# A change to a kernel

A Trainium2 kernel in raw Bass. Each change is traced through the code before it is run; then its result is given, and at the end why.

## The inputs

From the reference program:

~~~python
kernel_name = 'mk_seq_preln_d2_jaxref_r8_2e0dbc'
~~~

The reference program's inputs, by name, type and shape:

~~~text
L0_attn_x: float32 [4, 1024, 128]
L0_attn_Wq: float32 [128, 128]
L0_attn_bq: float32 [128]
L0_attn_Wk: float32 [128, 128]
L0_attn_bk: float32 [128]
L0_attn_Wv: float32 [128, 128]
L0_attn_bv: float32 [128]
L0_attn_Wo: float32 [128, 128]
L0_attn_bo: float32 [128]
L0_ffn_Wr: float32 [128, 8]
L0_ffn_br: float32 [8]
L0_ffn_W1: float32 [8, 128, 128]
L0_ffn_b1: float32 [8, 128]
L0_ffn_W2: float32 [8, 128, 128]
L0_ffn_b2: float32 [8, 128]
L1_attn_Wq: float32 [128, 128]
L1_attn_Wk: float32 [128, 128]
L1_ffn_weight: float32 [128, 128]
L1_ffn_disha: float32 [64, 128]
~~~

## The kernel

This version passes the check below. Parts that the changes do not touch are left out, as marked.

~~~python
from collections import deque
from contextlib import ExitStack
import numpy as np
import concourse.bass as bass
from concourse import mybir
F32 = mybir.dt.float32
BF16 = mybir.dt.bfloat16
U32 = mybir.dt.uint32
ALU = mybir.AluOpType
ACT = mybir.ActivationFunctionType
AX = mybir.AxisListType
P = 128
B, S, D = 4, 1024, 128
H, HD = 16, 8
E, CAP = 8, B * S // 8
TILES = B * S // P
CH = 4
CW = CH * P
CHUNKS = TILES // CH
EPS = 1e-5
GH = 4
NG = B * H // GH
KB = S // P
QC = S // CW
NPROD = 6
Q_PART = (0, 1, 2, 0, 1, 0)
K_PART = (0, 0, 0, 1, 1, 2)
BIASROWS, MAXROWS = 6, 2
AROWS = NPROD * HD + BIASROWS
# ... lines 30 to 36 stand in the diff
    return (np.ascontiguousarray(a, np.float32).view(np.uint32) & np.uint32(0xFFFF0000)).view(np.float32)
def constants():
    pos = np.arange(S) - S // 2
    slopes = np.power(np.float32(2.0 ** (-8.0 / H)), np.arange(1, H + 1, dtype=np.float32)).astype(np.float32)
    s0 = top(slopes)
    s1 = top(slopes - s0)
    s2 = top(slopes - s0 - s1)
    krows = np.ones((BIASROWS + MAXROWS, S), np.float32)
    qrows = np.zeros((2, BIASROWS, GH, QC, 2, CW), np.float32)
# ... lines 46 to 51 left out
    r, k = np.arange(P)[:, None] % 64, np.arange(P)[None, :]
    idm = np.stack([r + 64 * a == k for a in range(2)], 1)
    after = np.stack([np.where(k > r + 64 * a, FILL, 0.0) for a in range(2)], 1)
    ahead = np.stack([np.where(r + 64 * a > k, FILL, 0.0) for a in range(2)], 1)
    at = np.arange(P) % 32
    sel = np.zeros((H, CHUNKS, CHUNKS, P), np.float32)
# ... lines 58 to 64 stand in the diff
        "c_identb": bf16_bits(np.eye(P)),
        "c_masks": bf16_bits(np.stack([idm, after, ahead], 1).reshape(P, 6 * P)),
        "c_ident": np.eye(P, dtype=np.float32),
        "c_sel": sel.reshape(P, CHUNKS * P),
# ... lines 69 to 75 stand in the diff
def attention_units():
    out = []
    for slot, c in enumerate(range(QC - 1, -1, -1)):
        last = CH * (c + 1)
        mixed = [kb for pair in zip(range(last // 2), range(last - 1, last // 2 - 1, -1)) for kb in pair]
        for kb in mixed:
            d = kb - CH * c
            q0 = P * max(d, 0)
            out.append((slot, c, kb, q0, CW - q0, d >= 0))
    return out
def max_units():
    out = []
    for slot, c in enumerate(range(QC - 1, -1, -1)):
        for t in range(CH * c, CH * c + CH):
            for kc in range(c + 1):
                w = min(CW, P * (t + 1) - CW * kc)
                for pairs in ([(0, 1)] if 2 * w <= CW else [(0,), (1,)]):
                    out.append((slot, t, kc, w, pairs))
    return out
UNITS = attention_units()
NU = len(UNITS)
FIRST = [min(u for u in range(NU) if UNITS[u][0] == s) for s in range(QC)]
# ... lines 98 to 100 left out
NM = len(MAXUNITS)
# ... lines 102 to 105 left out
VGROUP = 1
def exp_items(u):
    return [(u, BOTH)] if 2 * UNITS[u][4] <= CW else [(u, PAIR), (u, NEAR), (u, FAR)]
# ... lines 109 to 111 left out
    slot, t, kc, w, pairs = MAXUNITS[k]
# ... lines 113 to 115 left out
def plan():
    SEM, DRAIN, COPY, CUT, HOP, MASK = 60, 170, 260, 500, 2600, 660
# ... lines 118 to 127 left out
    while s_todo or a_todo or v_todo or t_todo:
        ways = []
        if s_todo:
            n, u, heads = s_todo[0]
            g, slot = n * NU + u, UNITS[u][0]
            if (n, slot) in rows_end and (g < NPROBS or g - NPROBS in pv_end):
# ... lines 134 to 143 left out
                banks = range(head, head + len(heads))
                ready = max([ring_free[i] for i in banks] + [rows_end[n, slot] if u in FIRST else 0])
# ... lines 146 to 150 left out
        if v_todo:
            n, u = v_todo[0]
            if (n, u + VGROUP - 1) in probs_done:
                ready = max(probs_done[n, u + i] for i in range(VGROUP))
                if u in FIRST:
                    ready = max(ready, o_end.get(n * QC + UNITS[u][0] - 1, 0))
# ... lines 157 to 162 left out
        if kind == "S":
            n, u, heads = s_todo.popleft()
            g, w = n * NU + u, UNITS[u][4]
            banks = range(head, head + len(heads))
# ... lines 167 to 181 left out
        elif kind == "A":
# ... lines 183 to 193 left out
        elif kind == "V":
# ... lines 195 to 206 left out
        else:
# ... lines 208 to 215 left out
            rows_end[n, slot] = act + HOP
    return order, exps_end, turn_use
ORDER, EXPS_END, TURN = plan()
def build(nc, x, Wq, bq, Wk, bk, Wv, bv, Wo, bo, Wr, br, W1, b1, W2, b2, W1q, W1k, Wf, disha, consts, out):
    ctx = ExitStack()
    with ctx:
        def sb(name, shape, dt=F32):
            return ctx.enter_context(nc.sbuf_tensor(name, shape, dt))
        def sem(name):
            return ctx.enter_context(nc.semaphore(name))
        bank2 = [ctx.enter_context(nc.psum_tensor(f"bank2_{i}", [P, 2 * CW], F32)) for i in range(2)]
        ring = ctx.enter_context(nc.psum_tensor("ring", [P, RING * CW], F32))
        sums = ctx.enter_context(nc.psum_tensor("sums", [P, CW], F32))
        half = [bank2[0][:, 0:CW], bank2[0][:, CW:2 * CW], bank2[1][:, 0:CW], bank2[1][:, CW:2 * CW]]
        b0, b1_, b2_ = (ring[:, CW * i:CW * i + CW] for i in range(RING))
        b3 = sums[:, :]
        q_dram = nc.dram_tensor("q_rows", (NG, 2, 2, NPROD, HD, S), BF16).ap()
# ... lines 233 to 239 stand in the diff
        half_pow = sb("half_pow", [P, TILES // 2])
        wq, wk, wv = sb("wq", [P, D]), sb("wk", [P, D]), sb("wv", [P, D])
        bqc, bkc = sb("bqc", [P, 1]), sb("bkc", [P, 1])
# ... lines 243 to 249 stand in the diff
            w1=sb("w1", [P, E, D]), w2=sb("w2", [P, E, D]), b1c=sb("b1c", [P, E]), b2b=sb("b2b", [P, E, D]),
            w1q=sb("w1q", [P, D]), w1k=sb("w1k", [P, D]), wf=sb("wf", [P, D]), dis=sb("dis", [P, D]))
        ot = sb("sums_in", [P, B, S])
        den = sb("denominators", [P, B, P])
        wts_in, xb_ready, bob_in = sem("wts_in"), sem("xb_ready"), sem("bob_in")
        o_in = [sem(f"o_in{b}") for b in range(B)]
        rden_ready = sem("rden_ready")
        def load_later_weights(queue):
            loads = [(w["wo"][H * d:H * d + H, :], Wo.rearrange("(h d) n -> d h n", d=HD)[d]) for d in range(HD)]
            loads += [(w["wr"][:, :], Wr), (w["brb"][:, :], br.partition_broadcast(P)), (w["rank"][:, :], consts["c_rank"]),
                      (w["sel"][:, :, :].rearrange("p c m -> p (c m)"), consts["c_sel"]),
                      (w["incl"][:, :], consts["c_incl"].bitcast(BF16)), (w["ones"][:, :], consts["c_ones"].bitcast(BF16)),
                      (w["samet"][:, :], consts["c_samet"]),
# ... lines 263 to 266 left out
            loads += [(w["dis"][rd * i:rd * i + rd, :], disha) for i in range(D // rd)]
            for dst, src in loads:
                queue.dma_start(dst, src).then_inc(wts_in, 16)
            queue.dma_start(w["b1c"][:, :], b1.rearrange("e f -> f e"), allow_slow_non_contiguous=True).then_inc(wts_in, 16)
        NLATER = HD + 13 + D // disha.shape[0] + 1
        def load_sums(sp, b):
            groups = slice(b * H // GH, (b + 1) * H // GH)
            sp.dma_start(ot[:, b, :], o_dram[groups, :, 0:HD].rearrange("g i r s -> r (g i) s")).then_inc(o_in[b], 16)
            sp.dma_start(den[:, b, :],
                         o_dram[groups, :, HD].rearrange("g i (j q) -> (g i) j q", q=P)).then_inc(o_in[b], 16)
# ... lines 277 to 283 stand in the diff
        def asb(name, shape, dt=F32):
            return att.enter_context(nc.sbuf_tensor(name, shape, dt))
        NBUF = H // GH
        v_all = asb("v_all", [P, NG, KB, GH, HD + 1])
        q_op = asb("q_operand", [P, NBUF, QC, 2, CW], BF16)
        k_op = asb("k_operand", [P, NBUF, 2, S], BF16)
        parts_out = [sem(f"parts_out{b}") for b in range(B)]
        NSTORE = 2 * 2 * NPROD
        NLOAD = 2 * (QC + 1)
        op_in = [sem(f"op_in{i}") for i in range(NBUF)]
        rows_in = sem("rows_in")
        NCONST = 6
        def load_operands(sp, n):
# ... lines 297 to 299 left out
            for h in range(2):
                rows = slice(64 * h, 64 * h + HD * NPROD)
                for c in range(QC):
                    sp.dma_start(q_op[rows, buf, c, :, :],
                                 q_dram[n, h, :, :, :, CW * c:CW * c + CW].rearrange("j p d s -> (p d) j s")).then_inc(op_in[buf], 16)
                sp.dma_start(k_op[rows, buf, :, :],
                             k_dram[n, h].rearrange("j p d s -> (p d) j s")).then_inc(op_in[buf], 16)
        with att:
            probs = asb("probs", [P, NPROBS, 2, 2, CW])
            xn = ot[:, :, :].rearrange("p b (u d) -> p (b u) d", d=D)
            stats = asb("stats0", [P, B, KB, 6])
            mv = asb("mv0", [P, B, KB, 2])
            ve = asb("ve0", [P, B, KB])
            rs = asb("rs0", [P, B, KB])
            nt = asb("nt0", [P, 2, KB])
            nm = asb("nm0", [P, B, KB])
            full, rest, xt = probs[:, 0], probs[:, 1], probs[:, 2, 0]
            late = (rows[:, :, :].rearrange("p u f -> p (u f)")[:, 0:3 * S].bitcast(BF16)
                    .rearrange("p (z a f) -> p z a f", z=2, a=3))
            parts = [asb(f"qk_parts{b}", [P, 2, 3, S], BF16) for b in range(B - 1)] + [late]
            bsc = asb("bsc", [P, 2])
            norm_in, var_ready, pow_ready, xn_ready = sem("norm_chain"), sem("var_ready"), sem("pow_ready"), sem("xn_ready")
            xt_psum, xt_ready, qk_psum, v_psum = sem("xt_psum"), sem("xt_ready"), sem("qk_psum"), sem("v_psum")
            bias_ready, hi_ready, parts_ready = sem("bias_ready"), sem("hi_ready"), sem("parts_ready")
            mid_ready, v_ready, ones_ready = sem("mid_ready"), sem("v_ready"), sem("ones_ready")
            half_ready = sem("half_ready")
            NW = 4
            NB = 3
            bias_in, xn_by_act, moments_ready = (sem(n) for n in ("bias_in", "xn_by_act", "moments_ready"))
            ON_DVE = KB // CH
# ... lines 330 to 333 left out
            def prepare_sync(sp):
                for b in range(B):
                    sp.dma_start(xn[:, b * KB:(b + 1) * KB, :],
                                 x[b].rearrange("(u p) d -> p u d", p=P)).then_inc(x_in[b], 16)
                sp.dma_start(identb[:, :], consts["c_identb"].bitcast(BF16)).then_inc(const_in, 16)
                sp.dma_start(masks[:, :, :, :].rearrange("p k a q -> p (k a q)"),
                             consts["c_masks"].bitcast(BF16)).then_inc(const_in, 16)
                for h in range(2):
                    sp.dma_start(q_op[64 * h + HD * NPROD:64 * h + AROWS, :, :, :, :].rearrange("r n c p f -> r (n c p f)"),
                                 consts["c_qrows"].bitcast(BF16)[h]).then_inc(const_in, 16)
                    sp.dma_start(k_op[64 * h + HD * NPROD:64 * h + SROWS, :, :, :].rearrange("r n p s -> r (n p) s"),
                                 consts["c_krows"].bitcast(BF16).unsqueeze(1)
                                 .to_broadcast([BIASROWS + MAXROWS, 2 * NBUF, S])).then_inc(const_in, 16)
# ... lines 347 to 351 left out
            def store(sp, k, job):
                b, c = k // QC, k % QC
                to = slice(CW * c, CW * c + CW)
                if job == 0:
                    sp.wait_ge(parts_ready, 2 * (k + 1))
                    sp.wait_ge(mid_ready, 2 * (k + 1))
                    sp.wait_ge(hi_ready, 2 * (k + 1))
                z, p = job // NPROD, job % NPROD
                rows, part = ((q_dram, Q_PART), (k_dram, K_PART))[z]
                sp.dma_start(rows[4 * b:4 * b + 4, :, :, p, :, to].rearrange("g h j d s -> (g h j) d s"),
# ... lines 362 to 368 stand in the diff
            def load_residuals(sp, s):
                if s == 0:
                    sp.wait_ge(parts_out[B - 1], 16 * NSTORE)
                sp.dma_start(rows[:, KB * s:KB * s + KB, X1:X1 + D],
                             x[s].rearrange("(u p) d -> p u d", p=P)).then_inc(xres_in, 16)
            def prepare_gpsimd(pool):
                nc.gpsimd.memset(half_pow[:, :], -0.5).then_inc(half_ready, 1)
                nc.gpsimd.memset(v_all[:, :, :, :, HD:HD + 1], 1.0).then_inc(ones_ready, 1)
                pool.wait_ge(half_ready, 1)
                def power(b):
                    pool.wait_ge(var_ready, b + 1)
                    nc.gpsimd.tensor_tensor(rs[:, b, :], ve[:, b, :], half_pow[:, 0:KB], ALU.pow).then_inc(pow_ready, 1)
                power(0)
                power(1)
                for k in range(CHUNKS):
                    if k % 2 == 0 and k // 2 + 2 < B:
                        power(k // 2 + 2)
                    for z in range(2):
                        pool.wait_ge(mid_ready, 2 * k + z + 1)
                        to = slice(CW * (k % 2), CW * (k % 2) + CW)
                        nc.gpsimd.tensor_tensor(parts[k // 2][:, z, 2, to], rest[:, k % 2, z, :],
                                                parts[k // 2][:, z, 1, to], ALU.subtract).then_inc(parts_ready, 1)
            def prepare_vector(dve):
# ... lines 392 to 396 left out
                def moments(b):
                    dve.wait_ge(x_in[b], 16)
                    for i in range(KB):
                        last = nc.vector.bn_stats(stats[:, b, i, :], xn[:, KB * b + i, :])
                    link(last)
                    for i in range(KB):
# ... lines 403 to 413 left out
                def norm_rows(k):
                    b = k // 2
                    dve.wait_ge(moments_ready, b + 1)
                    for u in range(CH * k, CH * k + CH):
                        last = nc.vector.tensor_scalar(xn[:, u, :], xn[:, u, :], rs[:, b, u % KB:u % KB + 1],
                                                       nm[:, b, u % KB:u % KB + 1], ALU.mult, ALU.add)
# ... lines 420 to 479 left out
            def prepare_scalar(act):
                act.dma_start(ident[:, :], consts["c_ident"]).then_inc(w_in, 16)
# ... lines 482 to 497 left out
                def norm_rows(k):
                    b = k // 2
                    act.wait_ge(moments_ready, b + 1)
                    for u in range(CH * k, CH * k + CH):
                        last = nc.scalar.activation(xn[:, u, :], xn[:, u, :], ACT.Identity,
                                                    bias=nm[:, b, u % KB:u % KB + 1],
                                                    scale=rs[:, b, u % KB:u % KB + 1])
                    last.then_inc(xn_by_act, 1)
                take(0)
                for k in range(CHUNKS):
                    if ON_DVE <= k + 1 + 1 < CHUNKS or k == 0:
                        for kk in range(ON_DVE, 2 + 1) if k == 0 else (k + 1 + 1,):
                            norm_rows(kk)
                    if k + 1 < CHUNKS:
                        take(k + 1)
                    for z, ps in enumerate((psQ, psK)):
# ... lines 514 to 516 left out
                        to = slice(CW * (k % 2), CW * (k % 2) + CW)
# ... lines 518 to 526 left out
            osum = asb("osum", [P, QC, CW])
            m_in = [sem(f"m_in{j}") for j in range(QC)]
            o_out = [sem(f"o_out{j}") for j in range(QC)]
            a_fill, a_read, ring_fill, ring_read = (sem(n) for n in ("a_fill", "a_read", "ring_fill", "ring_read"))
            cut_chain, cut_ready, low_ready = sem("cut_chain"), sem("cut_ready"), sem("low_ready")
            o_clear, masked, pv_done, o_ready = (sem(n) for n in ("o_clear", "masked", "pv_done", "o_ready"))
# ... lines 533 to 538 left out
            def _(sp):
# ... lines 540 to 543 left out
                        for m in range(MAXROWS):
                            r = (h * MAXROWS + m) * 2 * CH
                            dst = q_op[64 * h + AROWS + m:64 * h + AROWS + m + 1, n % NBUF, c, :, :]
                            sp.dma_start(dst.rearrange("o p (t q) -> o (p t) q", q=P),
                                         mrows[r:r + 2 * CH, slot, :]).then_inc(m_in[slot], 16)
                prepare_sync(sp)
# ... lines 550 to 556 stand in the diff
                    if kind == "A" and jobs:
                        store(sp, *jobs.popleft())
                    elif kind == "A" and n >= 5 and args[0] % 8 == 4 and clears:
                        clear_slots(sp, clears.popleft())
                    if kind == "S" and n not in begun:
                        begun.add(n)
                        if 7 <= n < 7 + B:
# ... lines 564 to 572 left out
                    if kind == "O":
# ... lines 574 to 576 left out
                        for i in range(GH):
                            sp.dma_start(o_dram[n, i, :, CW * c:CW * c + CW],
                                         osum[32 * i:32 * i + HD + 1, slot, :]).then_inc(o_out[slot], 16)
                    elif kind == "T":
# ... lines 581 to 583 left out
                load_sums(sp, B - 1)
            @block.tensor
            def _(pe):
                prepare_tensor(pe)
                pe.wait_ge(v_ready, CHUNKS)
                pe.wait_ge(hi_ready, 2 * CHUNKS)
                pe.wait_ge(const_in, 16 * NCONST)
                def max_scores(n, k):
# ... lines 592 to 599 left out
                    if diag:
                        for a in range(2):
                            for h in range(2):
                                rows = slice(64 * h, 64 * h + 64)
                                ends = ps[:, h, 0:w * len(pairs)].rearrange("p (j f) -> p j f", f=w)[:, :, w - P + 64 * a:w]
                                nc.tensor.matmul(ends, masks[rows, 0, a, :],
                                                 masks[rows, 1, a:a + 1, 64 * a:P].to_broadcast([64, len(pairs), P - 64 * a]),
                                                 start=a == 0, stop=False, skip_group_check=True)
                    for j, p in enumerate(pairs):
                        for h in range(2):
                            rows = slice(64 * h, 64 * h + AROWS)
# ... lines 611 to 623 left out
                def scores(n, u, heads, use):
# ... lines 625 to 631 left out
                    for bank, (h, pairs) in enumerate(heads, bank0):
                        rows = slice(64 * h, 64 * h + SROWS)
# ... lines 634 to 645 left out
                def weighted_sums(n, u):
# ... lines 647 to 654 left out
                    for i in range(GH):
                        last = nc.tensor.matmul(psO[32 * i:32 * i + HD + 1, q0:q0 + w], v_all[:, n, kb, i, :],
                                                probs[:, u % NPROBS, i // 2, i % 2, 0:w], start=u in FIRST, stop=u in LAST,
                                                tile_position=(0, 32 * i))
# ... lines 659 to 669 left out
            def _(dve):
                prepare_vector(dve)
                dve.wait_ge(hi_ready, 2 * CHUNKS)
                nc.vector.memset(psO, 0.0).then_inc(o_clear, 1)
                for n in range(NG):
                    if n >= 2:
                        dve.wait_ge(cut_ready, QC * (n - 1))
                    for k, (slot, t, kc, w, pairs) in enumerate(MAXUNITS):
                        dve.wait_ge(a_fill, n * NM + k + 1)
                        src = psA[(n * NM + k) % 2][:, :, 0:w * len(pairs)].rearrange("p h (j f) -> p h j f", f=w)
# ... lines 680 to 685 left out
                for b in range(B - 1):
                    dve.wait_ge(o_in[b], 32)
                    nc.vector.reciprocal(den[:, b, :], den[:, b, :]).then_inc(rden_ready, 1)
            @block.scalar
            def _(act):
                def exps(n, u, heads, use):
# ... lines 692 to 697 left out
                    src = psS[:, bank:bank + len(heads), 0:w * len(pairs)].rearrange("p k (j f) -> p k j f", f=w)
                    dst = probs[:, u % NPROBS, h0:h0 + len(heads), pairs[0]:pairs[-1] + 1, 0:w]
                    nc.scalar.activation(dst, src, ACT.Exp).then_inc(ring_read, 1)
# ... lines 701 to 713 left out
                for kind, n, *args in ORDER:
                    if kind == "S":
                        exps(n, *args)
                    elif kind == "T":
                        maxima_rows(n, *args)
                    elif kind == "O":
                        sums_out(n, *args)
            @block.gpsimd
            def _(pool):
                links = [0]
                def mask(n, u):
                    pool.wait_ge(ring_read, EXPS_END[n, u])
                    tri = probs[:, u % NPROBS, :, :, 0:P].rearrange("p h j q -> p (h j) q")
                    nc.gpsimd.affine_select(out=tri, in_=tri, compare_op=ALU.is_ge, fill=0.0, base=0,
# ... lines 728 to 737 left out
                        first = low_max[:, n % 2, :, :]
                    nc.gpsimd.tensor_copy(hi, first).then_inc(cut_chain, 1)
                    links[0] += 1
                    pool.wait_ge(cut_chain, links[0])
                    nc.gpsimd.tensor_tensor(mid, first, hi, ALU.subtract).then_inc(cut_ready, 1)
                def add_bias(j):
# ... lines 744 to 751 stand in the diff
                prepare_gpsimd(pool)
                biased = 0
                for kind, n, *args in ORDER:
                    if kind == "M" and n >= 12 and biased < CHUNKS:
                        add_bias(biased)
                        biased += 1
                    if kind == "M":
                        mask(n, *args)
                    elif kind == "F":
# ... lines 761 to 775 stand in the diff
        ways = []
        for j, a in enumerate(at):
# ... lines 778 to 784 stand in the diff
                ready = max(ready, done[held[0], j - held[1]] + HOP)
            if a < at[j - 1] or j == 0:
                ways.append((max(ready, free[engine]), -a, j))
        start, _, j = min(ways)
        name, engine, time, _ = STAGES[at[j]]
        free[engine] = done[name, j] = start + time
        order.append((name, j))
        at[j] += 1
# ... lines 793 to 802 stand in the diff
    aqk = sb("aqk", [P, D])
    wft = sb("wft", [P, D])
    at = sb("at", [P, 2, CW])
    xn2 = sb("xn2", [P, TILES, D])
    xt2 = sb("xt2", [P, 2, CW])
    stats2, mv2 = sb("stats2", [P, TILES, 6]), sb("mv2", [P, TILES, 2])
    ve2, rs2, nt2 = sb("ve2", [P, TILES]), sb("rs2", [P, TILES]), sb("nt2", [P, 3, TILES])
    lg, ex, hot = sb("lg", [P, TILES, E]), sb("ex", [P, TILES, E]), sb("hot", [P, TILES, E])
# ... lines 811 to 817 stand in the diff
    ye = sb("ye", [P, E, CH, D])
    x2 = xn2
    stats, mv = sb("stats1", [P, 2, TILES, 6]), sb("mv1", [P, 2, TILES, 2])
    ve, rs, nt = sb("ve1", [P, 2, TILES]), sb("rs1", [P, 2, TILES]), sb("nt1", [P, 2, 2, TILES])
    XE, DEEP = 4, 2
    xe = sb("xe", [P, XE, CH, D + 4])
    xt3, ut = sb("xt3", [P, DEEP, CW]), sb("ut", [P, DEEP, CW])
    th, ee = sb("th", [P, CH, P]), sb("ee", [P, DEEP, CH, P])
    inv = sb("inv", [P, TILES])
    xn4, xt4 = sb("xn4", [P, DEEP, CH, D]), sb("xt4", [P, DEEP, CW])
    res = sb("res", [P, 2, CH, D])
    v_chain = sem("v_chain")
    rb_psum, at_ready, proj_psum, x1_ready, x1_out = (sem(n) for n in ("rb_psum", "at_ready", "proj_psum", "x1_ready", "x1_out"))
    ve2_ready, pw2_ready, scales_ready, xn2_ready = (sem(n) for n in ("ve2_ready", "pw2_ready", "scales_ready", "xn2_ready"))
    t2_psum, xt2_ready, lg_psum, lg_taken, lg_ready, ex_ready = (
# ... lines 833 to 841 stand in the diff
    xe_ready, t3_psum, xt3_ready, u_psum, ut_ready = (sem(n) for n in ("xe_ready", "t3_psum", "xt3_ready", "u_psum", "ut_ready"))
    s_psum, th_ready, ee_ready, em_ready, mix_psum, x3_ready = (sem(n) for n in ("s_psum", "th_ready", "ee_ready", "em_ready", "mix_psum", "x3_ready"))
# ... lines 844 to 850 stand in the diff
    ROUND_AT = [QC * b + QC + 2 for b in range(B)]
    round_of = {u: r for r, (a, z) in enumerate(ROUNDS) for u in range(a, z)}
    TICKS = CHUNKS + 4
    block = ctx.enter_context(nc.Block())
    @block.sync
# ... lines 856 to 873 stand in the diff
                dst = out[b].rearrange("(u t) d -> t u d", t=32)[:, CH * j:CH * j + CH, :]
                sp.dma_start(dst, res[32 * b:32 * b + 32, j % 2, :, :]).then_inc(res_out[j % 2], 16)
        for i in range(2):
            sp.wait_ge(res_out[i], 16 * B * CHUNKS // 2)
    @block.gpsimd
    def _(pool):
        def power(k):
            pool.wait_ge(ve2_ready, k + 1)
            c = slice(CH * k, CH * k + CH)
            nc.gpsimd.tensor_tensor(rs2[:, c], ve2[:, c], half_pow[:, 0:CH], ALU.pow).then_inc(pw2_ready, 1)
        def send_rows(u):
            pool.wait_ge(row_ready, u + 1)
# ... lines 886 to 896 stand in the diff
            ins.then_inc(p_chain, 1)
            pool.wait_ge(p_chain, links[0])
        def scales_of(z, j):
            pool.wait_ge(ve_ready[z], j + 1)
            c = slice(CH * j, CH * j + CH)
            v, r, t = ve[:, z, c], rs[:, z, c], nt[:, z, 0, c]
            link(nc.gpsimd.tensor_tensor(r, v, half_pow[:, 0:CH], ALU.pow))
# ... lines 904 to 906 left out
            link(nc.gpsimd.tensor_tensor(t, t, r, ALU.mult))
            nc.gpsimd.tensor_tensor(nt[:, z, 1, c], mv[:, z, c, 0], t, ALU.mult).then_inc(nt_ready[z], 1)
        def mask(j):
            pool.wait_ge(ee_ready, j + 1)
            nc.gpsimd.tensor_tensor(ee[:, j % DEEP], ee[:, j % DEEP], samet[:, :].unsqueeze(1).to_broadcast([P, CH, P]),
                                    ALU.mult).then_inc(em_ready, 1)
# ... lines 913 to 927 stand in the diff
            elif name == "p1":
                scales_of(1, j)
    @block.vector
    def _(dve):
        chain = [0]
        def link(ins):
# ... lines 934 to 936 left out
        dve.wait_ge(o_in[B - 1], 32)
        nc.vector.reciprocal(den[:, B - 1, :], den[:, B - 1, :]).then_inc(rden_ready, 1)
        def divide(k):
# ... lines 940 to 943 left out
            nc.vector.tensor_tensor(at[:, k % 2, :], ot[:, b, CW * c:CW * c + CW], psRb[k % 2], ALU.mult).then_inc(at_ready, 1)
        def add(k):
            dve.wait_ge(proj_psum, k + 1)
            if k == 0:
                dve.wait_ge(xb_ready, CHUNKS)
            x1 = rows[:, CH * k:CH * k + CH, X1:X1 + D]
            nc.vector.tensor_tensor(x1, x1, psProj[k % 2].rearrange("p (i d) -> p i d", i=CH), ALU.add).then_inc(x1_ready, 1)
            dve.wait_ge(x1_ready, k + 1)
            for u in range(CH * k, CH * k + CH):
                last = nc.vector.bn_stats(stats2[:, u, :], rows[:, u, X1:X1 + D])
# ... lines 954 to 967 left out
        def take_logits(k):
            dve.wait_ge(lg_psum, k + 1)
            if k == 0:
                dve.wait_ge(wts_in, 16 * n_later)
            nc.vector.tensor_tensor(lg[:, CH * k:CH * k + CH, :], psT2[k % 2][:, 0:CH * E].rearrange("p (u e) -> p u e", e=E),
                                    brb[:, :].unsqueeze(1).to_broadcast([P, CH, E]), ALU.add).then_inc(lg_taken, 1)
        def choose(r):
            a, z = ROUNDS[r]
            c, n = slice(a, z), z - a
            wide = lambda v: v.unsqueeze(2).to_broadcast([P, n, E])
            dve.wait_ge(lg_taken, z // CH)
            link(nc.vector.tensor_reduce(col[:, 0, c], lg[:, c, :], AX.X, ALU.max))
            nc.vector.tensor_tensor(lg[:, c, :], lg[:, c, :], wide(col[:, 0, c]), ALU.subtract).then_inc(lg_ready, 1)
            dve.wait_ge(lg_ready, r + 1)
            link(nc.vector.tensor_scalar(hot[:, c, :], lg[:, c, :], 0.0, None, ALU.is_equal))
            link(nc.vector.tensor_tensor(hot[:, c, :], hot[:, c, :], rank[:, :].unsqueeze(1).to_broadcast([P, n, E]), ALU.mult))
            link(nc.vector.tensor_reduce(col[:, 1, c], hot[:, c, :], AX.X, ALU.max))
            link(nc.vector.tensor_tensor(hot[:, c, :], hot[:, c, :], wide(col[:, 1, c]), ALU.is_equal))
            nc.vector.tensor_copy(hotb[:, c, :], hot[:, c, :]).then_inc(hot_ready, 1)
            dve.wait_ge(ex_ready, r + 1)
            link(nc.vector.tensor_reduce(col[:, 2, c], ex[:, c, :], AX.X, ALU.add))
            link(nc.vector.reciprocal(col[:, 3, c], col[:, 2, c]))
        def place(r):
            a, z = ROUNDS[r]
            c, n = slice(a, z), z - a
            dve.wait_ge(pos_psum, r + 1)
            link(nc.vector.tensor_tensor(pos[:, c, :], psPos.rearrange("p (u e) -> p u e", e=E)[:, c, :], hot[:, c, :], ALU.mult))
            link(nc.vector.tensor_reduce(col[:, 4, c], pos[:, c, :], AX.X, ALU.add))
            link(nc.vector.tensor_scalar(col[:, 5, c], col[:, 4, c], float(CAP), None, ALU.is_lt))
            nc.vector.tensor_tensor(gate[:, c], col[:, 5, c], col[:, 3, c], ALU.mult)
            link(nc.vector.tensor_scalar(col[:, 1, c], col[:, 1, c], -float(CAP), float(CAP * E + NOWHERE), ALU.mult, ALU.add))
            link(nc.vector.tensor_tensor(col[:, 4, c], col[:, 4, c], col[:, 1, c], ALU.add))
            link(nc.vector.scalar_tensor_tensor(col[:, 4, c], col[:, 5, c], -float(NOWHERE), col[:, 4, c], ALU.mult, ALU.add))
            nc.vector.tensor_copy(rows[:, c, GATE], gate[:, c])
            nc.vector.tensor_copy(slot[:, c], col[:, 4, c]).then_inc(slot_ready, 1)
        divide(0)
        for t in range(TICKS):
            if t < CHUNKS:
                add(t)
                if t + 1 < CHUNKS:
                    divide(t + 1)
                scales(t)
            if 0 <= t - 3 < CHUNKS:
# ... lines 1011 to 1017 left out
            if t == 1:
                dve.wait_ge(fold_psum, 1)
                nc.vector.tensor_copy(aqk[:, :], psFold[:, 0:P])
                nc.vector.tensor_tensor(wft[:, :], psFold[:, P:2 * P], dis[:, :], ALU.add).then_inc(fold_ready, 1)
        dve.wait_ge(slot_ready, len(ROUNDS))
# ... lines 1023 to 1028 stand in the diff
            nc.vector.tensor_tensor(yb[:, e % 2, :, :], psY[e % 2].rearrange("p (a d) -> p a d", a=CH),
                                    b2b[:, e:e + 1, :].to_broadcast([P, CH, D]), ALU.add).then_inc(yb_ready, 1)
            dve.wait_ge(yb_ready, e + 1)
            for a in range(CH):
                last = nc.vector.scalar_tensor_tensor(ye[:, e, a, :], yb[:, e % 2, a, :], es[:, e, a, GATE:GATE + 1],
                                                      es[:, e, a, X1:X1 + D], ALU.mult, ALU.add)
            last.then_inc(ye_ready, 1)
        def moments(z, j):
            c = range(CH * j, CH * j + CH)
            for u in c:
                last = nc.vector.bn_stats(stats[:, z, u, :], x2[:, u, :])
# ... lines 1040 to 1046 left out
        def mix(j):
            dve.wait_ge(mix_psum, j + 1)
            for k in range(2):
                v = psMix[k].rearrange("p (i c) -> p i c", i=2)
                last = nc.vector.reciprocal(inv[:, CH * j + 2 * k:CH * j + 2 * k + 2], v[:, :, D])
            link(last)
            for i in range(CH):
                u = CH * j + i
                c0 = (i % 2) * (CW // 2)
                last = nc.vector.scalar_tensor_tensor(x2[:, u, :], psMix[i // 2][:, c0:c0 + D], inv[:, u:u + 1],
                                                      x2[:, u, :], ALU.mult, ALU.add)
            last.then_inc(x3_ready, 1)
            dve.wait_ge(x3_ready, j + 1)
            moments(1, j)
        def add_out(j):
            dve.wait_ge(f_psum, j + 1)
            if j >= 2:
                dve.wait_ge(res_out[j % 2], 16 * B * (j // 2))
            nc.vector.tensor_tensor(res[:, j % 2, :, :], x2[:, CH * j:CH * j + CH, :],
# ... lines 1066 to 1072 stand in the diff
            elif name == "add":
                add_out(j)
    @block.tensor
    def _(pe):
        pe.wait_ge(wts_in, 16 * n_later)
        def reciprocals(k):
# ... lines 1079 to 1081 left out
            for i in range(CH):
                last = nc.tensor.matmul(psRb[k % 2][:, P * i:P * i + P], sel[:, CH * c + i, :], den[:, b, :], start=True, stop=True)
# ... lines 1084 to 1091 left out
        def turned(k):
# ... lines 1093 to 1095 left out
            for i in range(CH):
                last = nc.tensor.transpose(psT2[k % 2][:, P * i:P * i + P], xn2[:, CH * k + i, :], ident[:, :])
            last.then_inc(t2_psum, 1)
        def logits(k):
            pe.wait_ge(xt2_ready, k + 1)
            for i in range(CH):
                last = nc.tensor.matmul(psT2[k % 2][:, E * i:E * i + E], xt2[:, k % 2, P * i:P * i + P], wr[:, :], start=True, stop=True)
            last.then_inc(lg_psum, 1)
        def positions(r):
            a, z = ROUNDS[r]
# ... lines 1106 to 1108 left out
            at_cols = lambda u: psPos[:, E * u:E * z]
            nc.tensor.matmul(at_cols(a), incl[:, :], hotb[:, a:z, :].rearrange("p u e -> p (u e)"), start=True, stop=False,
                             skip_group_check=True)
            for u in range(z - 1):
                to = max(u + 1, a)
                last = nc.tensor.matmul(at_cols(to).rearrange("p (u e) -> p u e", e=E), ones[:, :],
                                        hotb[:, u:u + 1, :].to_broadcast([P, z - to, E]), start=False, stop=u == z - 2,
                                        skip_group_check=True)
            last.then_inc(pos_psum, 1)
        nc.tensor.matmul(psFold[:, 0:P], w1q[:, :], w1k[:, :], start=True, stop=True)
        nc.tensor.transpose(psFold[:, P:2 * P], wf[:, :], ident[:, :]).then_inc(fold_psum, 1)
        pe.wait_ge(rden_ready, B)
        reciprocals(0)
        reciprocals(1)
        for t in range(TICKS):
            if t < CHUNKS:
                project(t)
                if t + 2 < CHUNKS:
                    reciprocals(t + 2)
            if 0 <= t - 2 < CHUNKS:
                turned(t - 2)
            if 0 <= t - 3 < CHUNKS:
                logits(t - 3)
# ... lines 1132 to 1137 stand in the diff
                pe.wait_ge(xgt_ready, e - 1)
            for a in range(CH):
                last = nc.tensor.transpose(psG[e % 2][:, P * a:P * a + P], es[:, e, a, XG:XG + D], ident[:, :])
            last.then_inc(g_psum, 1)
        def expert_in(e):
            pe.wait_ge(xgt_ready, e + 1)
            if e >= 2:
                pe.wait_ge(hid_ready, e - 1)
            nc.tensor.matmul(psZ[e % 2], w1[:, e, :], xgt[:, e % 2, :], start=True, stop=True).then_inc(z_psum, 1)
        def expert_out(e):
            pe.wait_ge(hid_ready, e + 1)
            if e >= 2:
                pe.wait_ge(yb_ready, e - 1)
# ... lines 1151 to 1153 left out
            last.then_inc(y_psum, 1)
        columns_of(0)
        for e in range(E + 1):
            if e + 1 < E:
                columns_of(e + 1)
            if e < E:
                expert_in(e)
            if e >= 1:
                expert_out(e - 1)
        def t3(j):
# ... lines 1164 to 1166 left out
            for i in range(CH):
                last = nc.tensor.transpose(psT3[:, P * i:P * i + P], xe[:, j % XE, i, 0:D], ident[:, :])
# ... lines 1169 to 1182 left out
        def mixed(j):
# ... lines 1184 to 1186 left out
            for i in range(CH):
                c0 = (i % 2) * (CW // 2)
                last = nc.tensor.matmul(psMix[i // 2][:, c0:c0 + D + 1], ee[:, j % DEEP, i, :], xe[:, j % XE, i, 0:D + 1],
# ... lines 1190 to 1219 left out
    def _(act):
# ... lines 1221 to 1235 left out
        def gated(r):
            act.wait_ge(slot_ready, r + 1)
            for u in range(*ROUNDS[r]):
                nc.scalar.mul(rows[:, u, XG:XG + D], xn2[:, u, :], gate[:, u:u + 1]).then_inc(row_ready, 1)
# ... lines 1240 to 1250 left out
        act.wait_ge(wts_in, 16 * n_later)
        def columns_of(e):
            act.wait_ge(g_psum, e + 1)
            if e >= 2:
                act.wait_ge(z_psum, e - 1)
            nc.scalar.copy(xgt[:, e % 2, :], psG[e % 2]).then_inc(xgt_ready, 1)
        def hidden(e):
            act.wait_ge(z_psum, e + 1)
            if e >= 2:
                act.wait_ge(y_psum, e - 1)
            nc.scalar.activation(hid[:, e % 2, :], psZ[e % 2], ACT.Relu, bias=b1c[:, e:e + 1]).then_inc(hid_ready, 1)
# ... lines 1262 to 1277 left out
        for name, j in LAST_ORDER:
# ... lines 1279 to 1290 left out
            elif name == "te":
# ... lines 1292 to 1294 left out
                nc.scalar.activation(th[:, :, :].rearrange("p i t -> p (i t)"), psS, ACT.Tanh,
                                     scale=1.0 / float(np.sqrt(np.float32(D)))).then_inc(th_ready, 1)
# ... lines 1297 to 1310 left out
def kernel(**inputs):
# ... lines 1312 to 1314 left out
    arrays, args, consts = {}, [], {}
    for name in _INS:
        a = np.ascontiguousarray(inputs[name])
        arrays[f"in_{name}"] = a
        args.append(nc.dram_tensor(f"in_{name}", a.shape, mybir.dt.from_np(a.dtype), kind="ExternalInput").ap())
    for name, a in constants().items():
        arrays[name] = a
        consts[name] = nc.dram_tensor(name, a.shape, mybir.dt.from_np(a.dtype), kind="ExternalInput").ap()
# ... lines 1323 to 1325 left out
~~~

## The check

Each version is built for the chip and then run in the instruction-level simulator with its race detector on. The run must end, and the outputs must be finite and agree with the reference within bounds. A version can fail by a data race, a semaphore race, a deadlock, NaN or inf, wrong values, a read of memory that it has not written, or a refusal by the build. The simulator fills memory that was never written with NaN and refuses most reads of bytes that still belong to an earlier tile. The race detector takes semaphore waits and drains, with what follows from them, as order. Queue order serves between TensorE's matmuls and transposes, except in the row-tile case below; on another engine it does not order a compute instruction's write after an earlier compute instruction's read, whatever the distance. It also counts as data races, when nothing orders them, two engines on one PSUM bank and 32-partition quadrant, reads included; two matmuls from different row tiles of one tiling mode into one bank and quadrant; and two Pool instructions in which different Q7 cores both read or both write the same 16 partitions, the cores being counted from each operand's start partition. A wait on an engine's compute instruction covers its earlier compute instructions. Most reads of SBUF or PSUM bytes last written under another tensor's name are refused, padding included.

## Change 1, to the kernel above

~~~diff
--- before.py
+++ after.py
@@ -30,7 +30,7 @@
 SROWS = AROWS + MAXROWS
 FILL = -3.0e38
 NOWHERE = 1 << 20
-XG, X1, TOK, GATE, ROW = 0, D, 2 * D, 2 * D + 1, 2 * D + 2
+XG, X1, GATE, ROW = 0, D, 2 * D, 2 * D + 1
 def bf16_bits(a):
     return (np.ascontiguousarray(a, np.float32).view(np.uint32) >> 16).astype(np.uint16)
 def top(a):
@@ -58,7 +58,6 @@
     for j in range(CHUNKS):
         sel[np.arange(P) % H, j, j, np.arange(P)] = 1.0
     fill = np.zeros((P, 2, ROW), np.uint32)
-    fill[:, :, TOK] = NOWHERE
     return {
         "c_qrows": bf16_bits(qrows.reshape(2, BIASROWS, GH * QC * 2 * CW)),
         "c_krows": bf16_bits(krows),
@@ -69,7 +68,6 @@
         "c_incl": bf16_bits(np.arange(P)[:, None] <= np.arange(P)[None, :]),
         "c_ones": bf16_bits(np.ones((P, P))),
         "c_fill": fill.reshape(P, 2 * ROW),
-        "c_tok": (P * np.arange(TILES)[None, :] + np.arange(P)[:, None]).astype(np.uint32),
         "c_samet": (at[:, None] == at[None, :]).astype(np.float32),
         "c_rank": np.tile((E - np.arange(E)).astype(np.float32), (P, 1)),
     }
@@ -233,7 +231,8 @@
         k_dram = nc.dram_tensor("k_rows", (NG, 2, 2, NPROD, HD, S), BF16).ap()
         o_dram = nc.dram_tensor("weighted_sums", (NG, GH, HD + 1, S), F32).ap()
         slots_dram = nc.dram_tensor("expert_rows", (E * CAP, ROW), F32).ap()
-        x2_dram = nc.dram_tensor("x2_rows", (B * S, D), F32).ap()
+        x1_dram = nc.dram_tensor("x1_rows", (B * S, D), F32).ap()
+        y_dram = nc.dram_tensor("expert_out", (E * CAP, D), F32).ap()
         ident = sb("ident", [P, P])
         identb = sb("identb", [P, P], BF16)
         masks = sb("masks", [P, 3, 2, P], BF16)
@@ -243,7 +242,6 @@
         bvb = sb("bvb", [P, D])
         rows = sb("rows", [P, TILES, ROW])
         fill = sb("fill", [P, 2, ROW], U32)
-        tok = sb("tok", [P, TILES], U32)
         w = dict(
             wo=sb("wo", [P, D]), bob=sb("bob", [P, D]), wr=sb("wr", [P, E]), brb=sb("brb", [P, E]), rank=sb("rank", [P, E]),
             sel=sb("sel", [P, CHUNKS, P]), incl=sb("incl", [P, P], BF16), ones=sb("ones", [P, P], BF16), samet=sb("samet", [P, P]),
@@ -277,7 +275,7 @@
         const_in = sem("const_in")
         w_in = sem("w_in")
         x_in = [sem(f"x_in{b}") for b in range(B)]
-        xres_in, fill_in, slots_clear, tok_ready = sem("xres_in"), sem("fill_in"), sem("slots_clear"), sem("tok_ready")
+        xres_in, fill_in, slots_clear = sem("xres_in"), sem("fill_in"), sem("slots_clear")
         scale = 1.0 / float(np.sqrt(np.float32(HD)))
         att = ExitStack()
         ctx.enter_context(att)
@@ -362,7 +360,7 @@
                              parts[b][:, z, part[p], to]).then_inc(parts_out[b], 16)
             def clear_slots(sp, i):
                 if i == 0:
-                    sp.wait_ge(fill_in, 32)
+                    sp.wait_ge(fill_in, 16)
                 n = 2 * P
                 sp.dma_start(slots_dram[n * i:n * i + n, :].rearrange("(p a) f -> p (a f)", a=2),
                              fill[:, :, :].rearrange("p a f -> p (a f)").bitcast(F32)).then_inc(slots_clear, 16)
@@ -550,7 +548,6 @@
                 jobs = deque((k, job) for k in range(QC, CHUNKS) for job in range(2 * NPROD))
                 sp.dma_start(w["bob"][:, :], bo.partition_broadcast(P)).then_inc(bob_in, 16)
                 sp.dma_start(fill[:, :, :].rearrange("p a f -> p (a f)"), consts["c_fill"]).then_inc(fill_in, 16)
-                sp.dma_start(tok[:, :], consts["c_tok"]).then_inc(fill_in, 16)
                 clears = deque(range(E * CAP // (2 * P)))
                 begun = set()
                 for kind, n, *args in ORDER:
@@ -744,8 +741,6 @@
                     if j == 0:
                         pool.wait_ge(xres_in, 16 * B)
                         pool.wait_ge(bob_in, 16)
-                        pool.wait_ge(fill_in, 32)
-                        nc.gpsimd.tensor_copy(rows[:, :, TOK].bitcast(U32), tok[:, :]).then_inc(tok_ready, 1)
                     x1 = rows[:, CH * j:CH * j + CH, X1:X1 + D]
                     nc.gpsimd.tensor_tensor(x1, x1, w["bob"][:, :].unsqueeze(1).to_broadcast([P, CH, D]),
                                             ALU.add).then_inc(xb_ready, 1)
@@ -761,15 +756,15 @@
                         cut_maxima(n, *args)
         later_stages(nc, ctx, sb, sem, w, dict(
             rows=rows, ot=ot, den=den, ident=ident, half_pow=half_pow, banks=half + [b0, b1_, b2_, b3],
-            wts_in=wts_in, o_in=o_in, xb_ready=xb_ready, rden_ready=rden_ready, n_later=NLATER, tok_ready=tok_ready,
-            slots_clear=slots_clear, slots_dram=slots_dram, x2_dram=x2_dram), out)
+            wts_in=wts_in, o_in=o_in, xb_ready=xb_ready, rden_ready=rden_ready, n_later=NLATER,
+            slots_clear=slots_clear, slots_dram=slots_dram, x1_dram=x1_dram, y_dram=y_dram), out)
 def last_plan():
-    STAGES = [("m0", "dve", 2500, None), ("p0", "pool", 2300, None), ("a0", "act", 1800, ("mixed", 4)), ("t3", "pe", 1200, ("x3", 1)),
+    STAGES = [("g", "pool", 5200, None), ("m0", "dve", 2500, None), ("p0", "pool", 2300, None), ("a0", "act", 1800, ("mixed", 4)), ("t3", "pe", 1200, ("x3", 1)),
               ("x3", "act", 650, ("s", 2)), ("u", "pe", 950, ("ut", 1)), ("ut", "act", 650, ("s", 2)), ("s", "pe", 1200, ("te", 1)),
               ("te", "act", 1350, ("mixed", 2)), ("mask", "pool", 1350, None), ("mixed", "pe", 1300, ("mix", 1)),
               ("mix", "dve", 4300, None), ("p1", "pool", 2300, None), ("a1", "act", 1800, ("t4", 2)), ("t4", "pe", 1200, ("x4", 1)),
               ("x4", "act", 650, ("f", 2)), ("f", "pe", 1200, ("add", 1)), ("add", "dve", 750, None)]
-    HOP = 120
+    HOP, LANDING = 120, 2000
     free = dict(dve=0.0, act=0.0, pe=0.0, pool=0.0)
     at, done, order = [0] * CHUNKS, {}, []
     while any(a < len(STAGES) for a in at):
@@ -778,7 +773,7 @@
             if a == len(STAGES):
                 continue
             name, engine, time, held = STAGES[a]
-            ready = done[STAGES[a - 1][0], j] + HOP if a else 0.0
+            ready = done[STAGES[a - 1][0], j] + (LANDING if name == "m0" else HOP) if a else 0.0
             if held and j >= held[1]:
                 if (held[0], j - held[1]) not in done:
                     continue
@@ -793,10 +788,10 @@
     return order
 LAST_ORDER = last_plan()
 def later_stages(nc, ctx, sb, sem, w, shared, out):
-    rows, ot, den, ident, half_pow, banks, slots_dram, x2_dram = (
-        shared[k] for k in ("rows", "ot", "den", "ident", "half_pow", "banks", "slots_dram", "x2_dram"))
-    wts_in, o_in, xb_ready, rden_ready, n_later, tok_ready, slots_clear = (
-        shared[k] for k in ("wts_in", "o_in", "xb_ready", "rden_ready", "n_later", "tok_ready", "slots_clear"))
+    rows, ot, den, ident, half_pow, banks, slots_dram, x1_dram, y_dram = (
+        shared[k] for k in ("rows", "ot", "den", "ident", "half_pow", "banks", "slots_dram", "x1_dram", "y_dram"))
+    wts_in, o_in, xb_ready, rden_ready, n_later, slots_clear = (
+        shared[k] for k in ("wts_in", "o_in", "xb_ready", "rden_ready", "n_later", "slots_clear"))
     wo, wr, brb, rank, sel, incl, ones = (w[k] for k in ("wo", "wr", "brb", "rank", "sel", "incl", "ones"))
     samet, w1, w2, b1c, b2b, w1q, w1k, wf, dis = (
         w[k] for k in ("samet", "w1", "w2", "b1c", "b2b", "w1q", "w1k", "wf", "dis"))
@@ -811,7 +806,7 @@
     hotb = sb("hotb", [P, TILES, E], BF16)
     pos = sb("pos", [P, TILES, E])
     col = sb("col", [P, 6, TILES])
-    gate, slot = sb("gate", [P, TILES]), sb("slot", [P, TILES], U32)
+    gate, slot, back = sb("gate", [P, TILES]), sb("slot", [P, TILES], U32), sb("back", [P, TILES], U32)
     es = rows[:, :, :].rearrange("p (e a) f -> p e a f", a=CH)
     xgt, hid = sb("xgt", [P, 2, CW]), sb("hid", [P, 2, CW])
     yb = sb("yb", [P, 2, CH, D])
@@ -833,9 +828,10 @@
         sem(n) for n in ("t2_psum", "xt2_ready", "lg_psum", "lg_taken", "lg_ready", "ex_ready"))
     hot_ready, pos_psum, slot_ready, row_ready, scattered = (sem(n) for n in ("hot_ready", "pos_psum", "slot_ready", "row_ready", "scattered"))
     es_in = [sem(f"es_in{e}") for e in range(E)]
-    g_psum, xgt_ready, z_psum, hid_ready, y_psum, yb_ready, ye_ready, x2_out = (
-        sem(n) for n in ("g_psum", "xgt_ready", "z_psum", "hid_ready", "y_psum", "yb_ready", "ye_ready", "x2_out"))
-    x2_in = [sem(f"x2_in{j}") for j in range(CHUNKS)]
+    g_psum, xgt_ready, z_psum, hid_ready, y_psum, yb_ready, ye_ready, y_out = (
+        sem(n) for n in ("g_psum", "xgt_ready", "z_psum", "hid_ready", "y_psum", "yb_ready", "ye_ready", "y_out"))
+    x2_in, y_in = ([sem(f"{n}{j}") for j in range(CHUNKS)] for n in ("x2_in", "y_in"))
+    back_psum, back_ready = sem("back_psum"), sem("back_ready")
     fold_psum, fold_ready = sem("fold_psum"), sem("fold_ready")
     ve_ready, nt_ready = ([sem(f"{n}{i}") for i in range(2)] for n in ("ve_ready", "nt_ready"))
     p_chain = sem("p_chain")
@@ -844,7 +840,7 @@
     xn4_ready, t4_psum, xt4_ready, f_psum, res_ready = (sem(n) for n in ("xn4_ready", "t4_psum", "xt4_ready", "f_psum", "res_ready"))
     res_out = [sem(f"res_out{i}") for i in range(2)]
     psRb, psProj, psT2, psPos = banks[0:2], banks[2:4], banks[4:6], banks[7]
-    psFold = banks[7]
+    psFold, psBack = banks[7], banks[6]
     psG, psZ, psY = banks[0:2], banks[2:4], banks[4:6]
     psT3, psU, psS, psMix, psT4, psOut = banks[0], banks[1], banks[2], banks[3:5], banks[5], banks[6]
     ROUNDS = [(KB * b, KB * b + KB) for b in range(B)]
@@ -856,18 +852,21 @@
     def _(sp):
         for k in range(CHUNKS):
             sp.wait_ge(x1_ready, k + 1)
-            sp.dma_start(x2_dram[CW * k:CW * k + CW, :].rearrange("(u p) d -> p u d", p=P),
+            sp.dma_start(x1_dram[CW * k:CW * k + CW, :].rearrange("(u p) d -> p u d", p=P),
                          rows[:, CH * k:CH * k + CH, X1:X1 + D]).then_inc(x1_out, 16)
+        sp.wait_ge(x1_out, 16 * CHUNKS)
+        for j in range(CHUNKS):
+            sp.wait_ge(row_ready, CH * (j + 1))
+            for b in range(B):
+                src = x1_dram[S * b:S * b + S, :].rearrange("(u t) d -> t u d", t=32)
+                sp.dma_start(x2[32 * b:32 * b + 32, CH * j:CH * j + CH, :], src[:, CH * j:CH * j + CH, :]).then_inc(x2_in[j], 16)
         sp.wait_ge(scattered, 16 * TILES)
-        sp.wait_ge(x1_out, 16 * CHUNKS)
         for e in range(E):
             sp.dma_start(es[:, e, :, :].rearrange("p a f -> p (a f)"),
                          slots_dram[CAP * e:CAP * e + CAP, :].rearrange("(p a) f -> p (a f)", a=CH)).then_inc(es_in[e], 16)
-        sp.wait_ge(x2_out, 16 * E * CH)
-        for j in range(CHUNKS):
-            for b in range(B):
-                src = x2_dram[S * b:S * b + S, :].rearrange("(u t) d -> t u d", t=32)
-                sp.dma_start(x2[32 * b:32 * b + 32, CH * j:CH * j + CH, :], src[:, CH * j:CH * j + CH, :]).then_inc(x2_in[j], 16)
+        for e in range(E):
+            sp.wait_ge(ye_ready, e + 1)
+            sp.dma_start(y_dram[CAP * e:CAP * e + CAP, :].rearrange("(p a) d -> p a d", a=CH), ye[:, e, :, :]).then_inc(y_out, 16)
         for j in range(CHUNKS):
             sp.wait_ge(res_ready, j + 1)
             for b in range(B):
@@ -886,11 +885,16 @@
             nc.gpsimd.indirect_dma_start(
                 out=slots_dram, out_offset=bass.IndirectOffsetOnAxis(ap=slot[:, u:u + 1], axis=0), in_=rows[:, u, :],
                 in_offset=None, bounds_check=E * CAP - 1, oob_is_err=False).then_inc(scattered, 16)
-        def send_tokens(e, a):
-            pool.wait_ge(ye_ready, e + 1)
-            nc.gpsimd.indirect_dma_start(
-                out=x2_dram, out_offset=bass.IndirectOffsetOnAxis(ap=es[:, e, a, TOK:TOK + 1].bitcast(U32), axis=0),
-                in_=ye[:, e, a, :], in_offset=None, bounds_check=B * S - 1, oob_is_err=False).then_inc(x2_out, 16)
+        def fetch(j):
+            if j == 0:
+                pool.wait_ge(back_ready, 1)
+                pool.wait_ge(y_out, 16 * E)
+            pool.wait_ge(x2_in[j], 16 * B)
+            for u in range(CH * j, CH * j + CH):
+                nc.gpsimd.indirect_dma_start(
+                    out=x2[:, u, :], out_offset=None, in_=y_dram,
+                    in_offset=bass.IndirectOffsetOnAxis(ap=back[:, u:u + 1], axis=0),
+                    bounds_check=E * CAP - 1, oob_is_err=False).then_inc(y_in[j], 16)
         links = [0]
         def link(ins):
             links[0] += 1
@@ -913,15 +917,12 @@
         for k in range(CHUNKS):
             power(k)
         pool.wait_ge(slots_clear, 16 * E * CAP // (2 * P))
-        pool.wait_ge(tok_ready, 1)
         for u in range(TILES):
             send_rows(u)
-        pool.wait_ge(x1_out, 16 * CHUNKS)
-        for e in range(E):
-            for a in range(CH):
-                send_tokens(e, a)
         for name, j in LAST_ORDER:
-            if name == "p0":
+            if name == "g":
+                fetch(j)
+            elif name == "p0":
                 scales_of(0, j)
             elif name == "mask":
                 mask(j)
@@ -1023,6 +1024,8 @@
         dve.wait_ge(row_ready, ROUNDS[-1][0])
         for u in range(*ROUNDS[-1]):
             nc.vector.tensor_scalar(rows[:, u, XG:XG + D], xn2[:, u, :], gate[:, u:u + 1], None, ALU.mult).then_inc(row_ready, 1)
+        dve.wait_ge(back_psum, 1)
+        nc.vector.tensor_copy(back[:, :], psBack[:, 0:TILES]).then_inc(back_ready, 1)
         nc.vector.memset(xe[:, :, :, D:D + 1], 1.0)
         for e in range(E):
             dve.wait_ge(y_psum, e + 1)
@@ -1066,7 +1069,7 @@
                                     psOut.rearrange("p (i d) -> p i d", i=CH), ALU.add).then_inc(res_ready, 1)
         for name, j in LAST_ORDER:
             if name == "m0":
-                dve.wait_ge(x2_in[j], 16 * B)
+                dve.wait_ge(y_in[j], 16 * CH)
                 moments(0, j)
             elif name == "mix":
                 mix(j)
@@ -1132,6 +1135,13 @@
             for r, at_tick in enumerate(ROUND_AT):
                 if t == at_tick + 1:
                     positions(r)
+        pe.wait_ge(slot_ready, len(ROUNDS))
+        for b in range(B):
+            for q in range(B):
+                last = nc.tensor.matmul(psBack[32 * b:32 * b + 32, 0:TILES].rearrange("p (w q) -> p w q", q=B)[:, :, q],
+                                        ident[:, 32 * q:32 * q + 32], col[:, 4, KB * b:KB * b + KB], start=True, stop=True,
+                                        tile_position=(0, 32 * b))
+        last.then_inc(back_psum, 1)
         def columns_of(e):
             pe.wait_ge(es_in[e], 16)
             if e >= 2:
~~~

### Trace

1. The diff, hunk by hunk.
 - Constants: `TOK` goes, `GATE` becomes 256, `ROW` 257; the nonzero `fill` entry and `c_tok` are dropped.
 - DRAM: `x2_dram` becomes `x1_dram`; `y_dram` [4096, 128] is new. SBUF: `tok` goes, `back` [P, 32] U32 comes.
 - Semaphores: `tok_ready` and `x2_out` go; `y_out`, `y_in[8]`, `back_psum`, `back_ready` come. The `fill_in` wait becomes 16, and the Pool's `fill_in` wait goes.
 - `last_plan`: a new first stage "g" on the Pool, with `LANDING` before "m0".
 - SP: x2 loads move before the expert loads, gated by `row_ready`; `ye` is stored to `y_dram`.
 - Pool: `send_tokens` becomes `fetch`, an indirect gather into `x2`.
 - DVE: copies `psBack` (banks[6]) to `back`; "m0" waits on `y_in`.
 - PE: sixteen matmuls into `psBack`.

2. Row layout. With D = 128: XG 0..127, X1 128..255, GATE 256, ROW 257. Does `late` still fit in `rows`? It takes 3*1024 of 32*257 = 8224 floats, so it fits. Does `send_rows` read an unwritten column? `rows[:, u, :]` spans 257 columns: XG comes from the gate multiply, X1 from the residuals, GATE from `tensor_copy(rows[:, c, GATE], gate[:, c])`. All written; no TOK column is left.

3. `fill_in`. One DMA now adds 16, and `clear_slots` waits 16. The `add_bias` wait on 32 went together with its only use, the TOK copy. `c_fill` is [P, 514] and `fill` flattens to 514; a clear covers 256 rows, 16 clears cover 4096, and Pool still waits `slots_clear` at 256. The former `tok_ready` wait guarded only the TOK column. Closed.

4. The permutation. `psBack[32b+m, w*4+q]` receives the sum over k of `ident[k, 32q+m] * col[k, 4, 8b+w]`, which is `col[32q+m, 4, 8b+w]`: token 1024b + 128w + 32q + m. The x2 layout "(u t) d -> t u d" with t = 32 puts token 1024b + 32U + t at partition 32b+t, column U. With U = 4w+q that is 1024b + 128w + 32q + t. First trip b = q = 0: tokens 0..31 at column 0. Middle, b = 2, q = 1, w = 3: token 2048+384+32+m, U = 13, 13*32 = 416; equal. Last, b = q = 3, w = 7: U = 31, 992 = 896+96. The indices agree.

5. Matmul legality. lhsT is [128, 32], rhs [128, 8], out 32 partitions from 32b with a column step of 4 in one bank: legal shapes, position (0, 32b), and every row tile is 0. Each `start=True` clears bits of the bank and quadrant; the Trainium skill (PSUM) says only bits are cleared, not data, and nothing here accumulates, so earlier columns survive. All 32 columns x 4 quadrants are written before the DVE copy, which waits `back_psum`, placed on the last matmul. TensorE matmuls finish in program order, as the Trainium skill (TensorE) says, so one increment serves.

6. Does `col[:, 4]` change under PE? PE waits `slot_ready` 4; `slot_ready` sits on the `tensor_copy` to `slot` after the linked final write of `col[:, 4]`. No printed write to `col` follows the last `place`. Positions for r = 3 are issued at tick ROUND_AT[3]+1 = 11 and TICKS = 12, so PE has issued all rounds before this wait. No cycle.

7. Bank 6 sharing. psRb 0-1, psProj 2-3, psT2 4-5, psPos and psFold 7; psG, psZ, psY use 0-5. Later `psOut` is bank 6, written by "f", which follows "mix" on DVE, behind the `back` copy on the same queue and through semaphores. The ring's earlier readers belong to the preceding block. No conflict on the printed lines.

8. x2 is xn2: does the early load overwrite live data? SP waits `row_ready` 4(j+1). For j = 0: units 0..3 multiplied on ACT, done reading. j = 5: 24, all of ACT's rounds. j = 7: 32, DVE's eight too. Can increments mix? DVE first waits `row_ready` 24, so counts to 24 are ACT's alone and the rest DVE's. The transposes `turned(k)` reading xn2 ran on PE at tick k+2, before `positions(r)` at 2r+5, whose result leads through `slot_ready` to `gated`. Thus PE's reads are ordered before the overwrite as well.

9. x1 in DRAM. Eight stores add 16 each; SP waits the full 128 before any load, so partial counts do not matter. That wait also precedes the `es` loads that overwrite `rows`, and `scattered` 512 covers the scatter reads of `rows`.

10. Expert store. `es` holds row CAP*e + 4p + a at (p, a); the store "(p a) d -> p a d" uses the same map. SP waits `ye_ready` e+1, incremented on the last of four products. Eight stores give 128 and `fetch` waits `16 * E` = 128. Could SP block the chain? Its x2 loads need only `row_ready`, raised before DVE's new `back_psum` wait; `es_in` then feeds PE, ACT, DVE. PE issues the back matmuls before `columns_of(0)` and needs only `slot_ready`. No cycle.

11. `fetch(j)`. The index is `back[:, u]`, 128 entries, written by DVE and awaited by `back_ready` at j = 0. It waits `x2_in[j]` 64 (four loads), so gather after load is ordered. Kept tokens take `ye`, which already holds gated output plus X1. A dropped token has an index near 2^20, over E*CAP-1 = 4095, with `oob_is_err=False`; its x1 row from the load should remain. That rests on a skipped gather leaving the destination alone; the Trainium skill does not say. The values are below 2^24, so an identity product in fp32 keeps them. Slots nobody fills hold zeros, so `ye` there is finite and `y_dram` is fully written.

12. Landing. Four gathers per j add 64; DVE waits `16 * CH` = 64, all of them. In `last_plan`, "g" precedes "m0" with every wait downstream; Pool reaches "g" 0 after all scatters. DVE and Pool loops test names and ignore the rest; the PE and ACT chains are partly left out, yet they already skipped foreign names. Memory shrinks slightly: `tok` traded for `back`, rows narrower. Semaphores number around 140, under the 256 on the core, of which some are reserved.

13. Weighing. No fault with a certain schedule appears. The riskiest new access is the x2 load over xn2, closed by `sp.wait_ge(row_ready, CH * (j + 1))`; the remaining doubt is the skipped gather rows. The forecast is a pass.

Verdict before the run: it passes the check (chance of passing: 84 in 100).

### Result

The version passed the check. It also gave the right result on a Trainium2 chip.

## Why change 1 passed

A near version read memory that it had not written, or went out of bounds:

~~~text
RuntimeError: Attempt to read data for sbuf tensor rows (id: 16) accessed memory that's partially uninitialized
~~~

From that version to this one:

~~~diff
--- before.py
+++ after.py
@@ -31,5 +31,5 @@
 FILL = -3.0e38
 NOWHERE = 1 << 20
-XG, X1, GATE, ROW = 0, D, 2 * D, 2 * D + 2
+XG, X1, GATE, ROW = 0, D, 2 * D, 2 * D + 1
 def bf16_bits(a):
     return (np.ascontiguousarray(a, np.float32).view(np.uint32) >> 16).astype(np.uint16)
@@ -831,5 +831,5 @@
     g_psum, xgt_ready, z_psum, hid_ready, y_psum, yb_ready, ye_ready, y_out = (
         sem(n) for n in ("g_psum", "xgt_ready", "z_psum", "hid_ready", "y_psum", "yb_ready", "ye_ready", "y_out"))
-    x2_in = [sem(f"x2_in{j}") for j in range(CHUNKS)]
+    x2_in, y_in = ([sem(f"{n}{j}") for j in range(CHUNKS)] for n in ("x2_in", "y_in"))
     back_psum, back_ready = sem("back_psum"), sem("back_ready")
     fold_psum, fold_ready = sem("fold_psum"), sem("fold_ready")
@@ -895,5 +895,5 @@
                     out=x2[:, u, :], out_offset=None, in_=y_dram,
                     in_offset=bass.IndirectOffsetOnAxis(ap=back[:, u:u + 1], axis=0),
-                    bounds_check=E * CAP - 1, oob_is_err=False).then_inc(x2_in[j], 16)
+                    bounds_check=E * CAP - 1, oob_is_err=False).then_inc(y_in[j], 16)
         links = [0]
         def link(ins):
@@ -1070,5 +1070,5 @@
         for name, j in LAST_ORDER:
             if name == "m0":
-                dve.wait_ge(x2_in[j], 16 * (B + CH))
+                dve.wait_ge(y_in[j], 16 * CH)
                 moments(0, j)
             elif name == "mix":
~~~

The place most easily broken is the row width. `send_rows` scatters the whole of `rows[:, u, :]`, so every column up to `ROW` needs a writer. With `ROW = 2 * D + 1` = 257 there are columns 0..127 (the gate multiply into XG), 128..255 (`load_residuals`, then the adds) and 256 (`rows[:, c, GATE]`); each is written. The rule comes from the check: a version can fail by a read of memory that it has not written.

The near version had `ROW = 2 * D + 2` = 258 while the `TOK` column and its `tensor_copy` were gone, so column 257 had no writer in its own layout. The message names `rows` as "partially uninitialized"; the reader is likely the scatter's `in_=rows[:, u, :]`, as no instruction is named. `ROW = 2 * D + 1` removes that column.

The near version also counted loads and gathers on one semaphore, `x2_in[j]`, with `16 * (B + CH)` = 128 for DVE, while `fetch` waits 64 on it. The gathers that add to it start only after that wait, in Pool order. The version here gives the gathers `y_in[j]`, 64 each. The message says nothing about this pair; its effect alone was not run.

The trace in hindsight. Step 2 decided it: it asks of each of the 257 columns who writes it. Step 8 holds: `row_ready` at 4(j+1) keeps the early load off live `xn2` rows. Step 12's "around 140" agrees with the printed lines, which declare 139 semaphores; left-out lines may add a few. False in step 10: the x2 loads need not only `row_ready` but also the `x1_out` wait of 128 that step 9 names; that wait adds no cycle, so the conclusion stands. Step 11 left open whether a skipped gather keeps its destination; the pass in the simulator and the right result on the chip support it for these inputs, if any token was dropped. Steps 6, 7 and 12 lean partly on left-out PE, ACT and DVE lines.

To carry over. When a field is removed from a packed row that is moved whole, recount the row width against the writers of each remaining column.
